# A change to a kernel

A Trainium2 kernel in raw Bass. Each change is traced through the code before it is run; then its result is given, and at the end why.

## The inputs

From the reference program:

~~~python
kernel_name = 'mk_gps_d2_gnn_r16_1be55d'
~~~

The reference program's inputs, by name, type and shape:

~~~text
x: float32 [625, 768]
src: int32 [10000]
dst: int32 [10000]
edge_type_8: int32 [10000]
L0_gnn_W1: float32 [8, 768, 768]
L0_gnn_root1: float32 [768, 768]
L0_gnn_b1: float32 [768]
L0_gnn_W2: float32 [8, 768, 768]
L0_gnn_root2: float32 [768, 768]
L0_gnn_b2: float32 [768]
L0_mix_W_qkv: float32 [768, 2304]
L0_mix_b_qkv: float32 [2304]
L0_mix_W_proj: float32 [768, 768]
L0_mix_b_proj: float32 [768]
L0_mix_random_features: float32 [256, 64]
L0_ffn_Wg: float32 [768, 8]
L0_ffn_bg: float32 [8]
L0_ffn_W1: float32 [8, 768, 192]
L0_ffn_b1: float32 [8, 192]
L0_ffn_W2: float32 [8, 192, 384]
L0_ffn_b2: float32 [8, 384]
L0_ffn_W3: float32 [8, 384, 768]
L0_ffn_b3: float32 [8, 768]
L1_gnn_W1: float32 [768, 1024]
L1_gnn_a_src1: float32 [4, 256]
L1_gnn_a_dst1: float32 [4, 256]
L1_gnn_b1: float32 [1024]
L1_gnn_g1: float32 [1024]
L1_gnn_be1: float32 [1024]
L1_gnn_Wr1: float32 [768, 1024]
L1_gnn_br1: float32 [1024]
L1_gnn_W2: float32 [1024, 768]
L1_gnn_a_src2: float32 [1, 768]
L1_gnn_a_dst2: float32 [1, 768]
L1_gnn_b2: float32 [768]
L1_gnn_g2: float32 [768]
L1_gnn_be2: float32 [768]
L1_gnn_Wr2: float32 [1024, 768]
L1_gnn_br2: float32 [768]
L1_mix_w_qkv: float32 [768, 2304]
L1_mix_w_proj: float32 [768, 768]
L1_mix_ln_in_g: float32 [768]
L1_mix_ln_in_b: float32 [768]
L1_mix_ln_out_g: float32 [768]
L1_mix_ln_out_b: float32 [768]
L1_ffn_router_w: float32 [768, 8]
L1_ffn_router_b: float32 [8]
L1_ffn_w1: float32 [8, 768, 1152]
L1_ffn_b1: float32 [8, 1152]
L1_ffn_w2: float32 [8, 1152, 768]
L1_ffn_b2: float32 [8, 768]
~~~

## The kernel

This version passes the check below. Parts that the changes do not touch are left out, as marked.

~~~python
from contextlib import ExitStack
import concourse.bass as bass
from concourse import mybir
F32 = mybir.dt.float32
F32R = mybir.dt.float32r
I32 = mybir.dt.int32
I16 = mybir.dt.int16
U16 = mybir.dt.uint16
U32 = mybir.dt.uint32
BF16 = mybir.dt.bfloat16
ALU = mybir.AluOpType
ACT = mybir.ActivationFunctionType
AX = mybir.AxisListType
ds = bass.ds
P = 128
NODES = 625
TILES = 5
# ... lines 18 to 25 left out
DIM = 768
KD = DIM // P
WCOL = 384
# ... lines 29 to 62 left out
GHEADS, GCOL = 4, 256
GAT1 = GHEADS * GCOL
# ... lines 65 to 79 left out
        self.eng, self.sem, self.before, self.n = eng, sem, 0, 0
# ... lines 81 to 87 left out
        self.before, self.n = self.start + per * i, 0
    def leave(self, times):
        assert self.n == self.per, (self.n, self.per)
        self.before, self.n = self.start + self.per * times, 0
def build(nc, a, out):
    with ExitStack() as ctx:
# ... lines 94 to 111 left out
        product_dram = dram("products", (HALVES, P, TILES * WCOL), F32)
# ... lines 113 to 139 left out
        ps = ctx.enter_context(nc.psum_tensor("banks", [P, 8, BANK], F32))
# ... lines 141 to 244 left out
        junk = [lt(f"junk{s}", [P, GCOL], F32) for s in range(2)]
# ... lines 246 to 248 left out
        with ExitStack() as here:
# ... lines 250 to 252 left out
            XL1 = {s: g12(f"xl_head{s}", [P, TILES, GCOL]) for s in (0, 2)}
            with ExitStack() as last:
                row1 = {n: allocator(last)[0](n + "1_row", [P, GAT1], F32) for n in ("b", "g")}
            XL1[1] = g12("xl_head1", [P, TILES, GCOL])
# ... lines 257 to 329 left out
        unit_ready = sem("unit_ready")
        unit_used = sem("unit_used")
# ... lines 332 to 341 left out
        prod_full = sem("prod_full")
        prod_used = sem("prod_used")
# ... lines 344 to 404 left out
        logit_ready = sem("logit_ready")
        relu_ready = sem("relu_ready")
# ... lines 407 to 410 left out
        xl_done = sem("xl_done")
# ... lines 412 to 421 left out
        o_used = sem("o_used")
# ... lines 423 to 431 left out
        U_XL = [U_MIX1 + 8, U_MIX1 + 8 + 2 * GHEADS]
        U_SKIP = [U_XL[0] + GHEADS, U_XL[1] + DIM // GCOL]
# ... lines 434 to 452 left out
        def unit_places(n):
            seen, table = {}, []
            for u, (l, v, j) in enumerate(UNITS[n]):
# ... lines 456 to 459 left out
                place, times, prior = seen.get((buffer, col), (len(seen), 0, -1))
                table.append((buffer, col, place, times, prior))
                seen[buffer, col] = (place, times + 1, u)
# ... lines 463 to 468 left out
        def t_target(n, l, v, ks):
            if l == 0:
                return at(XT, slice(None), slice(ks[0], ks[-1] + 1), slice(v % 2 * P, (v % 2 + 1) * P))
            return at(hT, slice(0, LAYERS[n][l][1]), slice(H_AT[n][l] + ks[0], H_AT[n][l] + ks[-1] + 1))
# ... lines 473 to 488 left out
        SET = 2 * TILES
# ... lines 490 to 492 left out
        PR_SKIP = [9 * SET, 9 * SET + GHEADS * TILES]
        PR_FFN = [4 * SET, PR_SKIP[1] + DIM // GCOL * TILES]
# ... lines 495 to 501 left out
        GAT = [(GHEADS, 1, KD), (1, DIM // GCOL, GAT1 // P)]
        SKIPS = DIM // GCOL * TILES
# ... lines 504 to 506 left out
        KEY_TILES = [slice(0, 2), slice(2, 4), slice(4, TILES)]
# ... lines 508 to 520 left out
        def mm3(pe, dst, s, m, start, stop, after=None):
            ins = pe.matmul(dst, s[0], m[0], start=start, stop=False)
            if after is not None:
                ins.then_inc(after, 1)
            pe.matmul(dst, s[0], m[1], start=False, stop=False)
            return pe.matmul(dst, s[1], m[0], start=False, stop=stop)
        def at(pair, *idx):
            return pair[0][idx], pair[1][idx]
# ... lines 529 to 538 left out
        def unit_view(slot, k, n, rows=P, col=0):
            return [w[0:rows, col:col + k * n].rearrange("p (k n) -> p k n", k=k) for w in W4[slot]]
# ... lines 541 to 549 left out
        def unit_cols(u):
            return KD * P if U_MIX <= u < U_PROJ else UNIT if u < U_XL[0] else KD * GCOL if u < U_XL[1] else GAT1 // P * GCOL
# ... lines 552 to 554 left out
        def groups_of(kd):
            return [range(c, min(c + 3, kd)) for c in range(0, kd, 3)]
        def chunk_of(g):
            return (XT, g) if g < KD else (XT_more, g - KD)
# ... lines 559 to 566 left out
        def _(sp):
            def load(u, src):
                if not (isinstance(u.n, int) and u.n < 2):
                    sp.wait_ge(unit_ready, u.n - 1)
# ... lines 571 to 656 left out
            for layer in range(2):
                units = DIM // GCOL if layer else GHEADS
                for first, name in ((U_XL, ("L1_gnn_W1", "L1_gnn_W2")), (U_SKIP, ("L1_gnn_Wr1", "L1_gnn_Wr2"))):
                    for c in range(units):
                        load(Unit(first[layer] + c), chunks(a[name[layer]])[:, :, c * GCOL:(c + 1) * GCOL])
# ... lines 662 to 666 left out
        def _(pool):
            def split(u, n, rows=P):
                s = u.slot
                pool.wait_ge(raw_ready[s], u.loads)
                if not (isinstance(u.n, int) and u.n < 2):
                    pool.wait_ge(unit_used, u.n - 1)
                hi, lo = at(W[s], slice(0, rows), slice(0, n))
                pool.tensor_tensor(hi, raw[s][0:rows, 0:n], zero_col[0:rows, :].broadcast_to([rows, n]), ALU.add).then_inc(hi_ready, 1)
                pool.wait_ge(hi_ready, u.n + 1)
                pool.tensor_tensor(lo, raw[s][0:rows, 0:n], f32(hi), ALU.subtract).then_inc(unit_ready, 1)
# ... lines 677 to 708 left out
            pool.wait_ge(unit_ready, U_ROOT2)
            split_rest(U_ROOT2, 1, 2, UNIT)
            split_rest(U_REL[1], RELS, 2, UNIT)
            def expert_rows(n):
                pool.memset(in_bias_f[:, :], 0.0).then_inc(consts, 1)
                pool.iota(iota_e[:, :], [[1, EXPERTS]], base=0, channel_multiplier=0, allow_small_or_imprecise_dtypes=True).then_inc(consts, 1)
                pool.iota(iota_m[:, :], [[1, MORE]], base=0, channel_multiplier=0, allow_small_or_imprecise_dtypes=True).then_inc(consts, 1)
                pool.memset(ones_e[:, :], 1.0).then_inc(consts, 1)
                pool.memset(restart_e[:, :, 1:CHOICES], 1.0).then_inc(consts, 1)
                pool.memset(restart_e[:, :, 0:1], 0.0).then_inc(consts, 1)
                pool.memset(before_e[:, :], 0.0).then_inc(consts, 1)
                pool.iota(iota_p[:, :], [[0, 1]], base=0, channel_multiplier=1, allow_small_or_imprecise_dtypes=True).then_inc(consts, 1)
                pool.memset(is_node[:, :], 0.0).then_inc(consts, 1)
                pool.iota(pad_place[:, :], [[-1, CHOSEN]], base=PAD_FROM + CHOSEN * LAST, channel_multiplier=-CHOSEN,
                          allow_small_or_imprecise_dtypes=True).then_inc(consts, 1)
                pool.wait_ge(consts, 14 + 10 * (n + 1))
                pool.affine_select(out=is_node[:, :], in_=is_node[:, :], compare_op=ALU.is_ge, fill=1.0, base=-LAST,
                                   pattern=[[0, 1]], channel_multiplier=1).then_inc(masks, 1)
                pool.affine_select(out=pad_place[:, :], in_=pad_place[:, :], compare_op=ALU.is_ge, fill=0.0, base=-LAST,
                                   pattern=[[0, CHOSEN]], channel_multiplier=1).then_inc(masks, 1)
                pool.affine_select(out=before_e[:, :], in_=before_e[:, :], compare_op=ALU.is_ge, fill=1.0, base=0,
                                   pattern=[[-1, P]], channel_multiplier=1).then_inc(masks, 1)
                pool.sem_inc(e_lo[n], RAWS)
                pool.wait_ge(cleared, 16)
                pool.wait_ge(placed, 2 * (n + 1))
                for t in range(TILES):
                    for k in range(CHOSEN):
                        j = t * CHOSEN + k
                        pool.indirect_dma_start(out=slot_rows_dram, out_offset=bass.IndirectOffsetOnAxis(ap=place[:, j:j + 1], axis=0),
                                                in_=XE[:, t, :], in_offset=None).then_inc(sent, 16)
                for b in range(2):
                    pool.wait_ge(y_out[n][b], 16 * len(range(b, XSLOTS, 2)))
                for t in range(TILES):
                    for k in range(CHOSEN):
                        j = t * CHOSEN + k
                        pool.indirect_dma_start(out=out_rows[n][k][:, t, :], out_offset=None, in_=slot_out_dram[n],
                                                in_offset=bass.IndirectOffsetOnAxis(ap=place[:, j:j + 1], axis=0)).then_inc(back[t], 16)
            after_phase(pool, 2)
            expert_rows(0)
            def lows(first, units):
                with pool.Fori(0, units // 2) as i:
                    for c in range(2):
                        u = Unit(first + c, i, 2)
                        n = unit_cols(first)
                        hi, lo = at(W[u.slot], slice(None), slice(0, n))
# ... lines 754 to 760 stand in the diff
        @block.scalar
        def _(act):
            def std_of(n):
                act.activation(warm[:, n:n + 1], eps_col[:, :], ACT.Sqrt)
                act.wait_ge(ln_var, TILES * (n + 1))
                act.activation(std[:, :], mv[:, :, 1], ACT.Sqrt, bias=eps_col[:, :]).then_inc(ln_std, 1)
            def transposes_hi(start, kd=KD):
                for t in range(TILES):
                    tile_hi(start, t, kd)
            def tile_hi(start, t, kd=KD):
                for i, ks in enumerate(groups_of(kd)):
                    g = start + t * len(groups_of(kd)) + i
                    (into, k), n = chunk_of(ks[0]), len(ks)
                    act.wait_ge(tr_full, g + 1)
                    act.activation(into[0][:, k:k + n, t * P:(t + 1) * P], ps[:, tr_bank(g), 0:n * P].rearrange("p (k n) -> p k n", k=n),
                                   ACT.Copy).then_inc(tr_hi, 1)
            def unit_hi(n):
                u = Unit(n)
                act.wait_ge(raw_ready[u.slot], u.loads)
                if n >= 2:
                    act.wait_ge(unit_used, n - 1)
                act.activation(W[u.slot][0][:, 0:unit_cols(n)], raw[u.slot][:, 0:unit_cols(n)], ACT.Copy).then_inc(hi_ready, 1)
            def value_hi(j):
                col, t = j // TILES, j % TILES
                act.wait_ge(prod_used, PR_V0 + j + 1)
                act.activation(value_cols(col, t, 0), by_head(v_f[j % 2]), ACT.Copy).then_inc(v_hi, 1)
            for h in range(2):
                act.dma_start(rf2[:, :, h * HEAD0:(h + 1) * HEAD0], a["L0_mix_random_features"].rearrange("(c p) d -> p c d", p=P)).then_inc(rf_in, 16)
            act.dma_start(bias_row[0][:, :], a["L0_mix_b_qkv"][2 * DIM:3 * DIM].partition_broadcast(P)).then_inc(bias_in, 16)
            act.dma_start(bias_row[1][:, :], a["L0_mix_b_proj"].partition_broadcast(P)).then_inc(bias_in, 16)
            act.dma_start(qk_bias[:, :], a["L0_mix_b_qkv"][0:2 * DIM].rearrange("(j p) -> p j", p=P), allow_slow_non_contiguous=True).then_inc(filled, 16)
            act.wait_ge(consts, 9)
            act.dma_start(sorted_dram.rearrange("(p c) o -> p (c o)", p=P), fill_i[:, :]).then_inc(filled, 16)
            act.wait_ge(early_full, 1)
            act.activation(rfT[0][:, :], ps[:, RF_BANK, 0:FEATS], ACT.Copy).then_inc(rf_hi, 1)
            std_of(0)
            unit_hi(U_V)
            transposes_hi(TR_0)
            unit_hi(U_V + 1)
            act.wait_ge(consts, 14)
            act.dma_start(slot_rows_dram.rearrange("(s p) d -> p s d", p=P), zero_row[:, :].unsqueeze(1).broadcast_to([P, XSLOTS, DIM])).then_inc(cleared, 16)
            for j in range(SET):
                value_hi(j)
                if j == TILES + 1:
# ... lines 805 to 851 left out
            def split_hi(u):
                act.wait_ge(raw_ready[u.slot], u.loads)
                act.wait_ge(unit_used, u.n - 1)
# ... lines 855 to 879 left out
            act.wait_ge(prod_used, PR_ROOT1 + SET)
# ... lines 881 to 987 left out
            for n, (rows, start) in enumerate(((Q, PR_Q), (K, PR_K))):
                unit_hi(U_MIX1 + 2 + 2 * n)
                for t in range(TILES):
                    act.wait_ge(prod_used, start + (ROW_DONE[t] if n == 0 else TILES + t + 1))
# ... lines 992 to 1008 left out
            unit_hi(U_XL[0])
            end_phase(act, "act", 4)
            transposes_hi(TR_XN1)
            unit_hi(U_XL[0] + 1)
            def gat(layer):
                heads, units, kd = GAT[layer]
                tiles = heads * TILES
                heads_seen = layer * GHEADS
                seen = heads_seen * TILES
                XL, PT, a_row = ((XL1, PT1, a_row1), (XL2, PT2, a_row2))[layer]
                def xl_chunk(h, u, t):
                    n = (h * units + u) * TILES + t
                    act.wait_ge(xl_full, seen + n + 1)
                    if h >= len(XL):
                        act.wait_ge(o_full, seen + (h - len(XL) + 1) * TILES)
                    act.activation(XL[h % len(XL)][0][:, t, u * GCOL:(u + 1) * GCOL], ps[:, n % 2, 0:GCOL], ACT.Copy).then_inc(xl_hi, 1)
                def weights_hi(g):
                    act.wait_ge(pt_full, seen + g + 1)
                    r = len(PT)
                    if g >= r:
                        act.wait_ge(o_full, seen + g - r + 1)
# ... lines 1030 to 1032 left out
                def output(g):
                    h, t = g // TILES, g % TILES
                    act.wait_ge(o_full, seen + g + 1)
                    act.wait_ge(inv_ready, seen + g + 1)
                    act.activation(wide[:, t, h * GCOL:(h + 1) * GCOL], ps[:, 6 + g % 2, 0:GCOL], ACT.Copy,
                                   scale=g_inv[:, g:g + 1]).then_inc(o_used, 1)
                def exponentials(g):
                    act.wait_ge(e_ready, seen + g + 1)
                    act.activation(g_e[g % 2][:, :], g_e[g % 2][:, :], ACT.Exp, bias=g_low[:, g % 2:g % 2 + 1], scale=-1.0).then_inc(e_exp, 1)
                def positive_part(g):
                    h, t = g // TILES, g % TILES
                    act.wait_ge(row_full, heads_seen + h + 1)
                    if g >= 2:
                        act.wait_ge(logit_ready, seen + g - 1)
                    act.activation(halves(g_relu[g % 2][:, :]), ps[:, 2:4, 0:HALF], ACT.Relu, bias=alpha_pos[h % 2][:, t:t + 1],
                                   scale=1.0 - SLOPE).then_inc(relu_ready, 1)
                for u in range(units):
                    for t in range(TILES):
                        xl_chunk(0, u, t)
                        if u > 0 and t == 0:
                            unit_hi(U_XL[1] + u + 1)
                if layer == 1:
                    unit_hi(U_SKIP[1] + 1)
# ... lines 1056 to 1059 left out
                if layer == 1:
                    act.wait_ge(xl_done, seen + heads * units * TILES)
# ... lines 1062 to 1066 left out
                    unit_hi(U_SKIP[1] + 2)
                    for g in range(tiles):
# ... lines 1069 to 1076 left out
                for g in range(tiles + 4):
                    h, t = g // TILES, g % TILES
                    if 0 <= g - 4 < tiles:
# ... lines 1080 to 1083 left out
                    if h + 1 < heads:
                        xl_chunk(h + 1, 0, t)
                    if 0 <= g - 2 < tiles:
                        weights_hi(g - 2)
                    if g < tiles:
                        exponentials(g)
                    if g + 1 < tiles:
                        positive_part(g + 1)
                    if t == 1 and h < heads:
                        unit_hi(U_XL[0] + 2 + h)
                    if g == tiles - 3:
                        act.wait_ge(xl_done, seen + heads * units * TILES)
                        for k, n in enumerate(("be", "br")):
                            act.dma_start(a_row[k][:, :], a[f"L1_gnn_{n}1"].partition_broadcast(P)).then_inc(late_in[0], 16)
                    if g == tiles - 1:
                        act.activation(warm[:, LN_GAT[0]:LN_GAT[0] + 1], eps_col[:, :], ACT.Sqrt)
                    if g > tiles:
                        tile_std(g - tiles - 1)
                for t in range(3, TILES):
                    tile_std(t)
                unit_hi(U_SKIP[0] + 2)
                unit_hi(U_SKIP[0] + 3)
                unit_hi(U_XL[1])
                transposes_hi(TR_H1, GAT1 // P)
                unit_hi(U_XL[1] + 1)
# ... lines 1109 to 1121 left out
        def _(vec):
# ... lines 1123 to 1151 left out
            def transposes_lo(start, kd=KD):
                for t in range(TILES):
                    tile_lo(start, t, kd)
            def tile_lo(start, t, kd=KD):
                for i, ks in enumerate(groups_of(kd)):
                    g = start + t * len(groups_of(kd)) + i
                    (into, k), n = chunk_of(ks[0]), len(ks)
                    vec.wait_ge(tr_hi, g + 1)
                    hi, lo = at(into, slice(None), slice(k, k + n), slice(t * P, (t + 1) * P))
                    vec.tensor_tensor(lo, ps[:, tr_bank(g), 0:n * P].rearrange("p (k n) -> p k n", k=n), f32(hi), ALU.subtract).then_inc(tr_done, 1)
            def add_products(start, rows, bias=None, units=2, cols=WCOL, first=0):
                for j in range(first * TILES, units * TILES):
# ... lines 1164 to 1166 left out
                    vec.wait_ge(prod_full, g + 1)
                    vec.tensor_tensor(rows[:, t, col], ps[:, g % 8, 0:cols],
                                      rows[:, t, col] if bias is None else bias[:, col], ALU.add).then_inc(prod_used, 1)
            def take_row(start, rows, i):
                c, t = ROW_ORDER[i]
                vec.wait_ge(prod_full, start + i + 1)
                vec.tensor_copy(rows[:, t, wcols(c)], ps[:, (start + i) % 8, 0:WCOL]).then_inc(prod_used, 1)
            def add_row_part(start, rows, i):
                c, t = ROW_ORDER[i]
                vec.wait_ge(prod_full, start + i + 1)
                vec.tensor_tensor(rows[:, t, wcols(c)], ps[:, (start + i) % 8, 0:WCOL], rows[:, t, wcols(c)], ALU.add).then_inc(prod_used, 1)
            def take_products(start, rows):
                for j in range(SET):
                    c, t = j // TILES, j % TILES
                    vec.wait_ge(prod_full, start + j + 1)
                    vec.tensor_copy(rows[:, t, wcols(c)], ps[:, (start + j) % 8, 0:WCOL]).then_inc(prod_used, 1)
# ... lines 1183 to 1197 left out
            def unit_lo(n):
                slot = n % 2
                hi, lo = at(W[slot], slice(None), slice(0, unit_cols(n)))
                vec.wait_ge(hi_ready, n + 1)
                vec.tensor_tensor(lo, raw[slot][:, 0:unit_cols(n)], f32(hi), ALU.subtract).then_inc(unit_ready, 1)
# ... lines 1203 to 1207 left out
            unit_lo(U_V)
# ... lines 1209 to 1215 left out
            unit_lo(U_V + 1)
            def value(j):
                vec.wait_ge(prod_full, PR_V0 + j + 1)
                if j >= 2:
                    vec.wait_ge(v_lo, j - 1)
                vec.tensor_tensor(v_f[j % 2][:, :], ps[:, v_bank(j), 0:WCOL], bias_row[0][:, wcols(j // TILES)], ALU.add).then_inc(prod_used, 1)
# ... lines 1222 to 1253 left out
            unit_lo(U_MIX)
# ... lines 1255 to 1269 left out
            def query_features(j, g):
                half, m = g // 2, g % 2
                hi, lo = at(phi_qT, slice(None), m, slice(None), cols_half(half))
# ... lines 1273 to 1294 left out
            unit_lo(U_MIX + 1)
            for part in kv:
                order.step(vec.memset(f32(part[:, :]), 0.0))
            for j in range(PAIRS):
                for n in range(3):
                    key_features(j, n)
                unit_lo(U_MIX + 2 * j + 2)
# ... lines 1302 to 1305 left out
                unit_lo(U_MIX + 2 * j + 3)
# ... lines 1307 to 1338 left out
            def split_lo(u):
                vec.wait_ge(hi_ready, u.n + 1)
                vec.tensor_tensor(W[u.slot][1][:, :], raw[u.slot][:, :], f32(W[u.slot][0][:, :]), ALU.subtract).then_inc(unit_ready, 1)
# ... lines 1342 to 1403 left out
            vec.wait_ge(prod_used, PR_ROOT2 + SET)
# ... lines 1405 to 1414 left out
            def experts(n):
# ... lines 1416 to 1552 left out
                lows = groups = 0
                def low():
                    nonlocal lows
                    u = lows
                    if u < SPLITS[n]:
                        rows, k, cols = unit_size(n, u)
                        buffer, col, _, _, _ = UNIT_AT[n][u]
                        hi, lo = at(W4[buffer], slice(0, rows), slice(col, col + k * cols))
                        vec.wait_ge(e_hi[n], u + 1)
                        vec.tensor_tensor(lo, RAW4[buffer][0:rows, col:col + k * cols], f32(hi), ALU.subtract).then_inc(e_lo[n], 1)
                        lows += 1
# ... lines 1564 to 1599 left out
                if n == 0:
                    for c in range(2):
                        unit_lo(U_MIX1 + c)
# ... lines 1603 to 1652 left out
            vec.wait_ge(prod_used, PR_V + SET)
# ... lines 1654 to 1683 left out
            def gat(layer):
                heads, units, kd = GAT[layer]
                tiles = heads * TILES
                heads_seen = layer * GHEADS
                seen = heads_seen * TILES
                XL, PT, a_row = ((XL1, PT1, a_row1), (XL2, PT2, a_row2))[layer]
                width = units * GCOL
                def xl_chunk(h, u, t):
                    n = (h * units + u) * TILES + t
                    vec.wait_ge(xl_hi, seen + n + 1)
                    chunk = ps[:, n % 2, 0:GCOL]
                    hi, lo = at(XL[h % len(XL)], slice(None), t, slice(u * GCOL, (u + 1) * GCOL))
                    order.step(vec.tensor_tensor(lo, chunk, f32(hi), ALU.subtract))
                    if n > 0:
                        vec.wait_ge(xl_done, seen + n)
                    for k in range(2):
                        sums = part_of[k][:, t, u:u + 1] if units > 1 else alpha[k][h % 2][:, t:t + 1]
                        col = slice((h * units + u) * GCOL, (h * units + u + 1) * GCOL)
# ... lines 1702 to 1704 left out
                        else:
                            ins.then_inc(xl_done, 1)
                def diagonal(h):
                    vec.wait_ge(xl_done, seen + (h + 1) * units * TILES)
# ... lines 1709 to 1719 left out
                def logits(g):
                    h, t, s = g // TILES, g % TILES, g % 2
                    vec.wait_ge(row_full, heads_seen + h + 1)
                    vec.wait_ge(relu_ready, seen + g + 1)
                    if g >= 2:
                        vec.wait_ge(p_ready, seen + g - 1)
                    e = g_e[s]
                    vec.scalar_tensor_tensor(halves(e[:, :]), ps[:, 2:4, 0:HALF], -SLOPE, halves(g_relu[s][:, :]),
                                             ALU.mult, ALU.subtract).then_inc(logit_ready, 1)
                    vec.wait_ge(logit_ready, seen + g + 1)
                    vec.tensor_tensor_reduce(e[:, :], e[:, :], absent[:, t, :], 1.0, 3e38, ALU.add, ALU.min,
                                             g_low[:, s:s + 1]).then_inc(e_ready, 1)
                def weights(g):
                    vec.wait_ge(e_exp, seen + g + 1)
                    if g >= 2:
                        vec.wait_ge(pt_full, seen + g - 1)
                    vec.scalar_tensor_tensor(g_p[g % 2][:, :], g_e[g % 2][:, :], 1.0, count[:, g % TILES, :], ALU.mult, ALU.mult,
                                             accum_out=g_sum[:, g:g + 1]).then_inc(p_ready, 1)
                def weights_lo(g):
                    vec.wait_ge(pt_hi, seen + g + 1)
# ... lines 1740 to 1746 left out
                for u in range(units):
                    for t in range(TILES):
                        xl_chunk(0, u, t)
                        if u > 0 and t == 0:
                            unit_lo(U_XL[1] + u + 1)
                diagonal(0)
                def skip_add(j):
                    c, t = j // TILES, j % TILES
                    into = X[:, t, c * GCOL:(c + 1) * GCOL]
                    vec.wait_ge(prod_full, PR_SKIP[1] + j + 1)
                    if c > 0:
                        vec.wait_ge(prod_used, PR_SKIP[1] + j - TILES + 1)
                    vec.tensor_tensor(into, into, ps[:, j % 2, 0:GCOL], ALU.add).then_inc(prod_used, 1)
                def output_row(t):
                    row = wide[:, t, 0:DIM].rearrange("p (c n) -> p c n", c=2)
                    vec.wait_ge(o_full, seen + t + 1)
                    vec.wait_ge(inv_ready, seen + t + 1)
                    vec.scalar_tensor_tensor(row, ps[:, 6:8, 0:WCOL], g_inv[:, t:t + 1], bias_row[0][:, :].rearrange("p (c n) -> p c n", c=2),
                                             ALU.mult, ALU.add).then_inc(o_used, 1)
                def norm_row(t):
                    vec.wait_ge(o_used, seen + t + 1)
# ... lines 1768 to 1773 left out
                def add_row(t):
# ... lines 1775 to 1777 left out
                    vec.wait_ge(prod_used, PR_SKIP[1] + SKIP_FIRST + 1 + t)
                    order.step(vec.scalar_tensor_tensor(X[:, t, :], wide[:, t, 0:DIM], rstd[:, t:t + 1], X[:, t, :], ALU.mult, ALU.add))
                    order.wait()
                def residual_stats(t):
                    vec.wait_ge(prod_used, PR_SKIP[1] + SKIPS - TILES + t + 1)
                    row_stats(X, t)
                if layer == 1:
# ... lines 1785 to 1787 left out
                    unit_lo(U_SKIP[1] + 1)
# ... lines 1789 to 1795 left out
                    unit_lo(U_SKIP[1] + 2)
# ... lines 1797 to 1800 left out
                    vec.wait_ge(prod_used, PR_SKIP[1] + SKIP_FIRST)
# ... lines 1802 to 1804 left out
                    skip_add(SKIP_FIRST)
                    for t in range(TILES):
                        output_row(t)
                        if t < FULL:
                            weights_lo(t + 1)
                        if t + 3 < TILES:
                            weights(t + 3)
                        norm_row(t)
                        if t > 0:
                            add_row(t - 1)
                        if SKIP_FIRST + 1 + t < SKIPS:
                            skip_add(SKIP_FIRST + 1 + t)
                        if t >= 3:
                            residual_stats(t - 3)
                    residual_stats(2)
                    for j in range(SKIP_FIRST + 1 + TILES, SKIPS - 1):
                        skip_add(j)
                    residual_stats(3)
                    add_row(FULL)
                    skip_add(SKIPS - 1)
                    residual_stats(FULL)
                    return
                rows, bias, gain = wide, row1["b"], row1["g"]
                def begin(t):
                    vec.wait_ge(o_used, seen + tiles - FULL + t)
                    vec.wait_ge(gat_in[0], 64)
                    order.step(vec.tensor_tensor(rows[:, t, :], rows[:, t, :], bias[:, :], ALU.add))
                    order.wait()
                    row_stats(rows, t, GAT1)
                    order.wait()
                    vec.bn_aggr(mv[:, t, :], stats[:, t, :, :]).then_inc(ln_var, 1)
                    vec.wait_ge(ln_var, TILES * LN_GAT[0] + t + 1)
                    order.step(vec.scalar_tensor_tensor(rows[:, t, :], rows[:, t, :], mv[:, t, 0:1], gain[:, :], ALU.subtract, ALU.mult))
                def finish(t):
                    vec.wait_ge(ln_std, std_count(LN_GAT[0]) + t)
                    order.step(vec.reciprocal(rstd[:, t:t + 1], std[:, t:t + 1]))
                    order.wait()
                    vec.wait_ge(late_in[0], 32)
                    order.step(vec.scalar_tensor_tensor(rows[:, t, :], rows[:, t, :], rstd[:, t:t + 1], a_row[0][:, :], ALU.mult, ALU.add))
                    order.wait()
                def skip_row(j):
                    n = PR_SKIP[0] + j
                    t, cols = j % TILES, slice(j // TILES * GCOL, (j // TILES + 1) * GCOL)
                    mine = rows[:, t, cols]
# ... lines 1849 to 1855 stand in the diff
                        weights_lo(g - 3)
                    if g < tiles:
                        logits(g)
                    if 0 <= g - 1 < tiles:
                        weights(g - 1)
                    if h + 1 < heads:
                        xl_chunk(h + 1, 0, t)
                        if t == FULL:
                            diagonal(h + 1)
                    if g >= tiles:
# ... lines 1866 to 1876 stand in the diff
                for j in range(FULL, heads * TILES):
                    skip_row(j)
                for t in range(TILES):
                    vec.wait_ge(prod_used, PR_SKIP[0] + (heads - 1) * TILES + t + 1)
                    vec.sem_inc(rows_ready, 1)
                transposes_lo(TR_H1, GAT1 // P)
            gat(0)
            end_phase(vec, "vec", 5)
            gat(1)
            end_phase(vec, "vec", 6)
            experts(1)
            for t in range(TILES):
                expert_sums(1, t)
            end_phase(vec, "vec", 7)
        @block.tensor
        def _(pe):
            def transposes(start, src, ready=None, kd=KD):
                g = start
                for t in range(TILES):
                    if ready is not None:
                        pe.wait_ge(rows_ready, ready + t + 1)
                    for ks in groups_of(kd):
                        if g >= 8:
                            pe.wait_ge(tr_done, g - 7)
                        for k in ks:
                            ins = pe.transpose(ps[:, g % 8, (k - ks[0]) * P:(k - ks[0] + 1) * P], src[:, t, k * P:(k + 1) * P], ident[:, :])
                        ins.then_inc(tr_full, 1)
                        g += 1
                return g
            def products(start, first, act_of, kd=KD, units=2, cols=WCOL):
                g = start
                for c in range(units):
                    pe.wait_ge(unit_ready, first + c + 1)
                    w = unit_view((first + c) % 2, kd, cols)
                    for t in range(TILES):
                        if g >= 8:
                            pe.wait_ge(prod_used, g - 7)
                        for k in range(kd):
                            act_t, m = act_of(k)
                            ins = mm3(pe, ps[:, g % 8, 0:cols], at(act_t, slice(None), m, slice(t * P, (t + 1) * P)), at(w, slice(None), k),
                                      k == 0, k == kd - 1, unit_used if c > 0 and t == 0 and k == 0 else None)
                        ins.then_inc(prod_full, 1)
                        g += 1
                used()
            def used(n=1):
                pe.drain().then_inc(unit_used, n)
# ... lines 1923 to 1929 left out
            def values(tiles, c):
                pe.wait_ge(unit_ready, U_V + c + 1)
                w = unit_view((U_V + c) % 2, KD, WCOL)
                for t in tiles:
                    j = c * TILES + t
                    pe.wait_ge(tr_done, TR_0 + max(2 * (t + 1), v_bank(j) + 1 + (8 if v_bank(j) < 2 else 0)))
                    if j >= 8:
                        pe.wait_ge(prod_used, PR_V0 + j - 7)
                    for k in range(KD):
                        act_t, m = chunk_of(k)
                        ins = mm3(pe, ps[:, v_bank(j), 0:WCOL], at(act_t, slice(None), m, slice(t * P, (t + 1) * P)), at(w, slice(None), k), k == 0, k == KD - 1)
                    ins.then_inc(prod_full, 1)
# ... lines 1942 to 1948 left out
            used()
# ... lines 1950 to 1952 left out
            used()
            def projection(n, j, half):
                u = U_MIX + 2 * j + n
                pe.wait_ge(unit_ready, u + 1)
                w = unit_view(u % 2, KD, P)
                for k in range(KD):
                    ins = mm3(pe, ps[:, (K_BANKS, Q_BANKS)[n].start + half, 0:HALF], at(w, slice(None), k), at(XT, slice(None), k, cols_half(half)),
                              k == 0, k == KD - 1)
                ins.then_inc(A_full, 1)
            def heads3(bank, cols, of, by, unit_done):
                for i, (a_of, a_by) in enumerate(((0, 0), (0, 1), (1, 0))):
                    for s in range(2):
                        own = slice(s * HEAD0, (s + 1) * HEAD0)
                        ins = pe.matmul(ps[:, bank.start + s, cols], of[a_of][own], by[a_by][own], start=(i == 0), stop=(i == 2))
                        if unit_done and i == 0 and s == 0:
                            ins.then_inc(unit_used, 1)
                return ins
            def key_features(j, n, unit_done=False):
                tiles = KEY_TILES[n]
                for t in range(tiles.start, tiles.stop):
                    i = t - tiles.start
                    ins = heads3(KEY_BANKS[n], slice(i * FEATS, (i + 1) * FEATS), at(kT, slice(None), slice(t * P, (t + 1) * P)), rfT,
                                 unit_done and i == 0)
                ins.then_inc(B_full, 1)
            def query_features(j, g, unit_done=False):
                half, m = g // 2, g % 2
                heads3(QUERY_BANKS[m], slice(0, HALF), at(rfT, slice(None), slice(m * P, (m + 1) * P)), at(qT, slice(None), cols_half(half)),
                       unit_done).then_inc(C_full, 1)
            def keys_values(j):
                for s in range(2):
                    for t in range(TILES):
                        rows_of = slice(0, LAST if t == FULL else P)
                        for h in range(2):
                            ins = pe.matmul(ps[:, O_BANKS.start, s * FEATS:(s + 1) * FEATS], attnT[s][rows_of, j, t * P:(t + 1) * P],
                                            phi_k[h][rows_of, s, t, :], start=(t == 0 and h == 0), stop=(t == FULL and h == 1))
                            if s == 0 and t == 0 and h == 0:
                                ins.then_inc(unit_used, 1)
                ins.then_inc(B_full, 1)
            def attention(j, half):
                for s in range(2):
                    for m in range(2):
                        ins = mm3(pe, ps[:, O_BANKS.start + half, 0:HALF], at(kv, slice(None), kv_block(s, m)),
                                  at(phi_qT, slice(None), m, s, cols_half(half)), s == 0 and m == 0, s == 1 and m == 1)
                return ins
            pe.transpose(ps[0:1, GROUP_BANK, 0:SLOTS], group_of[0:SLOTS, :], ident[0:SLOTS, 0:SLOTS]).then_inc(early_full, 1)
            pe.wait_ge(prod_used, PR_V0 + 8)
            for half in range(2):
                projection(0, 0, half)
            for j in range(PAIRS):
# ... lines 2002 to 2008 left out
                else:
                    pe.wait_ge(prod_used, PR_V0 + SET)
# ... lines 2011 to 2040 left out
            products(PR_PROJ, U_PROJ, lambda k: (attnT, k))
            end_phase(pe, "pe", 1)
            def part_rows(layer, n, used_before):
                h, t = n // TILES, n % TILES
                unit = U_REL[layer] + h
                if t == 0:
                    pe.wait_ge(unit_ready, unit + 1)
# ... lines 2048 to 2051 left out
                w = unit_view(unit % 2, KD, WCOL)
                for k in range(KD):
                    ins = mm3(pe, ps[:, part_bank(layer, n), 0:WCOL], at(XT, slice(None), k, slice(t * P, (t + 1) * P)), at(w, slice(None), k),
                              k == 0, k == KD - 1, unit_used if used_before and k == 0 else None)
                ins.then_inc(part_full, 1)
            def edge_slot(s, unit_done):
# ... lines 2058 to 2063 left out
                for n in range(2):
                    ins = pe.matmul(ps[:, 2 * (s % 2) + n, 0:HALF], src_hot[k][:, :], dst_hot[k][:, cols_half(n)], start=True, stop=True)
                    if unit_done and n == 0:
                        ins.then_inc(unit_used, 1)
                ins.then_inc(slot_full, 1)
            def means(layer, r, unit_done):
                for c in range(2):
                    for t in range(TILES):
# ... lines 2072 to 2082 left out
                        for src in range(TILES):
                            for part, cols in ((hi, wide_cols), (lo, WCOL)) if src < FULL else ((lo, WCOL), (hi, wide_cols)):
                                begin, end = src == 0 and part is hi, src == FULL and part is hi
                                ins = pe.matmul(ps[:, agg_bank(m), 0:cols], A_r[:, t, src, :], part[:, src, 0:cols], start=begin, stop=end)
                                if unit_done and c == 0 and t == 0 and begin:
                                    ins.then_inc(unit_used, 1)
                        ins.then_inc(agg_full, 1)
            products(PR_ROOT1, U_ROOT1, chunk_of)
            pe.wait_ge(prod_used, PR_ROOT1 + SET)
# ... lines 2092 to 2101 left out
            products(PR_ROOT2, U_ROOT2, chunk_of)
            pe.wait_ge(prod_used, PR_ROOT2 + SET)
# ... lines 2104 to 2108 left out
            def experts(n):
                transposes(TR_FFN[n], XE, ROWS_FFN[n])
                pe.wait_ge(gate_split, n + 1)
                for c in range(2):
                    pe.wait_ge(tr_done, TR_FFN[n] + 2 * -(-(c + 1) * HALF // P))
                    for k in range(KD):
                        ins = mm3(pe, ps[0:EXPERTS, c, 0:HALF], at(gate_w, slice(None), k), at(XT, slice(None), k, cols_half(c)), k == 0, k == KD - 1)
# ... lines 2116 to 2134 left out
                for j in range(2 * TILES):
                    pe.wait_ge(prod_used, PR_FFN[n] + j - 7)
                    c, t = j // TILES, j % TILES
                    pe.matmul(ps[:, (PR_FFN[n] + j) % 8, 0:WCOL], combT[:, t * P:(t + 1) * P], out_b[:, wcols(c)], start=True, stop=True).then_inc(prod_full, 1)
                pe.wait_ge(prod_used, PR_FFN[n] + SET)
# ... lines 2140 to 2167 left out
                def layer(l, v):
# ... lines 2169 to 2179 left out
                    for j in range(parts(n, l)):
# ... lines 2181 to 2183 left out
                        w = unit_view(buffer, per, cols_of, rows, col)
                        if j == 0:
                            pe.wait_ge(t_lo[n], group_of[l, v])
                        for k in range(per):
                            chunk = j * per + k
                            if l == 0:
                                s = at(XT, slice(None), chunk, slice(v % 2 * P, (v % 2 + 1) * P))
                            else:
                                s = at(hT, slice(0, rows), H_AT[n][l] + chunk)
                            for c, (bank, cols, width) in enumerate(banks):
# ... lines 2194 to 2196 left out
                                ins = mm3(pe, ps[:, bank, 0:width], s, at(w, slice(None), k, cols), begin, chunk == k_of - 1,
# ... lines 2198 to 2219 left out
            def rows_products(tr, src, ready, start, first):
# ... lines 2221 to 2230 left out
                def product(i):
                    c, t = ROW_ORDER[i]
                    if t == 0:
                        pe.wait_ge(unit_ready, first + c + 1)
                    pe.wait_ge(tr_done, tr + 2 * (t + 1))
                    pe.wait_ge(prod_used, start + i - 7)
                    w = unit_view((first + c) % 2, KD, WCOL)
                    for k in range(KD):
                        ins = mm3(pe, ps[:, (start + i) % 8, 0:WCOL], at(XT, slice(None), k, slice(t * P, (t + 1) * P)), at(w, slice(None), k),
                                  k == 0, k == KD - 1, unit_used if k == 0 and i == ROW_ORDER.index((0, FULL)) + 1 else None)
                    ins.then_inc(prod_full, 1)
# ... lines 2242 to 2247 left out
                used()
            rows_products(TR_MIX_IN, XM, ROWS_MIX_IN, PR_Q, U_MIX1)
            for n, start in ((1, PR_K), (2, PR_V)):
                products(start, U_MIX1 + 2 * n, chunk_of)
            pe.wait_ge(prod_used, PR_V + SET)
# ... lines 2253 to 2270 left out
            def gat(layer):
                heads, units, kd = GAT[layer]
                tiles = heads * TILES
                heads_seen = layer * GHEADS
                seen = heads_seen * TILES
                XL, PT = ((XL1, PT1), (XL2, PT2))[layer]
                def xl_chunk(h, u, t):
                    n = (h * units + u) * TILES + t
                    unit = U_XL[layer] + h * units + u
                    if t == 0:
                        pe.wait_ge(unit_ready, unit + 1)
                    if n >= 2:
                        pe.wait_ge(xl_done, seen + n - 1)
                    w = unit_view(unit % 2, kd, GCOL)
                    for k in range(kd):
                        act_t, m = chunk_of(k)
                        ins = mm3(pe, ps[:, n % 2, 0:GCOL], at(act_t, slice(None), m, slice(t * P, (t + 1) * P)), at(w, slice(None), k), k == 0, k == kd - 1)
                    ins.then_inc(xl_full, 1)
                    if t == FULL:
                        used()
                def source_row(h):
                    pe.wait_ge(diag_ready, seen + (h + 1) * TILES)
                    if h > 0:
                        pe.wait_ge(logit_ready, seen + h * TILES)
# ... lines 2295 to 2297 left out
                def weights_t(g):
                    pe.wait_ge(p_ready, seen + g + 1)
                    if g > 0:
                        pe.wait_ge(pt_done, seen + g)
                    for t in range(TILES):
                        ins = pe.transpose(ps[:, 4 + t // FULL, (t % FULL) * P:(t % FULL + 1) * P], g_p[g % 2][:, t * P:(t + 1) * P], ident[:, :])
                    ins.then_inc(pt_full, 1)
                def output(g):
                    h = g // TILES
                    pe.wait_ge(pt_done, seen + g + 1)
                    ring = (2, 1)[layer]
                    if g >= ring:
                        pe.wait_ge(o_used, seen + g - ring + 1)
                    cols = (GCOL, WCOL)[layer]
                    for c in range(units * GCOL // cols):
                        for t in range(TILES):
                            ins = mm3(pe, ps[:, 6 + (g % 2 if layer == 0 else c), 0:cols], at(PT[g % len(PT)], slice(None), t),
                                      at(XL[h % len(XL)], slice(None), t, slice(c * cols, (c + 1) * cols)), t == 0, t == FULL)
                    ins.then_inc(o_full, 1)
                for u in range(units):
                    for t in range(TILES):
                        xl_chunk(0, u, t)
                def skip_product(j):
                    c, t = j // TILES, j % TILES
                    unit = U_SKIP[1] + c
                    if t == 0:
                        pe.wait_ge(unit_ready, unit + 1)
                    if j < 2:
                        pe.wait_ge(xl_done, seen + units * TILES)
                    else:
                        pe.wait_ge(prod_used, PR_SKIP[1] + j - 1)
                    w = unit_view(unit % 2, kd, GCOL)
                    for k in range(kd):
                        act_t, m = chunk_of(k)
                        ins = mm3(pe, ps[:, j % 2, 0:GCOL], at(act_t, slice(None), m, slice(t * P, (t + 1) * P)), at(w, slice(None), k), k == 0, k == kd - 1)
                    ins.then_inc(prod_full, 1)
                    if t == FULL:
                        used()
                if layer == 1:
                    for j in range(2):
                        skip_product(j)
                    source_row(0)
                    for j in range(2, SKIP_FIRST):
                        skip_product(j)
                    weights_t(0)
                    for t in range(TILES):
                        skip_product(SKIP_FIRST + t)
                        if t < FULL:
                            weights_t(t + 1)
                        output(t)
# ... lines 2348 to 2353 stand in the diff
                    if h + 1 < heads:
# ... lines 2355 to 2366 stand in the diff
            gat(0)
            end_phase(pe, "pe", 5)
            gat(1)
            end_phase(pe, "pe", 6)
            experts(1)
            end_phase(pe, "pe", 7)
_INPUTS = ['x', 'src', 'dst', 'edge_type_8', 'L0_gnn_W1', 'L0_gnn_root1', 'L0_gnn_b1', 'L0_gnn_W2', 'L0_gnn_root2', 'L0_gnn_b2',
           'L0_mix_W_qkv', 'L0_mix_b_qkv', 'L0_mix_W_proj', 'L0_mix_b_proj', 'L0_mix_random_features',
           'L0_ffn_Wg', 'L0_ffn_bg', 'L0_ffn_W1', 'L0_ffn_b1', 'L0_ffn_W2', 'L0_ffn_b2', 'L0_ffn_W3', 'L0_ffn_b3',
           'L1_gnn_W1', 'L1_gnn_a_src1', 'L1_gnn_a_dst1', 'L1_gnn_b1', 'L1_gnn_g1', 'L1_gnn_be1', 'L1_gnn_Wr1', 'L1_gnn_br1',
           'L1_gnn_W2', 'L1_gnn_a_src2', 'L1_gnn_a_dst2', 'L1_gnn_b2', 'L1_gnn_g2', 'L1_gnn_be2', 'L1_gnn_Wr2', 'L1_gnn_br2',
           'L1_mix_w_qkv', 'L1_mix_w_proj', 'L1_mix_ln_in_g', 'L1_mix_ln_in_b', 'L1_mix_ln_out_g', 'L1_mix_ln_out_b',
           'L1_ffn_router_w', 'L1_ffn_router_b', 'L1_ffn_w1', 'L1_ffn_b1', 'L1_ffn_w2', 'L1_ffn_b2']
def kernel(**inputs):
    import numpy as np
    import concourse.bacc as bacc
    from concourse.bass_utils import run_bass_kernel_spmd
    nc = bacc.Bacc("TRN2", target_bir_lowering=False, num_devices=1)
    arrays, views = {}, {}
    for name in _INPUTS:
        arrays[name + "_in"] = np.ascontiguousarray(inputs[name])
        views[name] = nc.dram_tensor(name + "_in", arrays[name + "_in"].shape, mybir.dt.from_np(arrays[name + "_in"].dtype), kind="ExternalInput").ap()
    result = nc.dram_tensor("rows_out", (NODES, DIM), F32, kind="ExternalOutput").ap()
    build(nc, views, result)
    got = run_bass_kernel_spmd(nc, [arrays], core_ids=[0])
    return got.results[0]["rows_out"]
~~~

## The check

Each version is built for the chip and then run in the instruction-level simulator with its race detector on. The run must end, and the outputs must be finite and agree with the reference within bounds. A version can fail by a data race, a semaphore race, a deadlock, NaN or inf, wrong values, a read of memory that it has not written, or a refusal by the build. The simulator fills memory that was never written with NaN and refuses most reads of bytes that still belong to an earlier tile.

## Change 1, to the kernel above

~~~diff
--- before.py
+++ after.py
@@ -754,7 +754,9 @@
                         pool.wait_ge(hi_ready, u.n + 1)
                         pool.tensor_tensor(lo, raw[u.slot][:, 0:n], f32(hi), ALU.subtract).then_inc(unit_ready, 1)
             lows(U_MIX1 + 2, 6)
-            lows(U_XL[0], 2 * GHEADS)
+            lows(U_XL[0], 2)
+            pool.wait_ge(unit_ready, U_SKIP[0] + 2)
+            lows(U_SKIP[0] + 2, 2)
             lows(U_XL[1], 2)
             after_phase(pool, 6)
             expert_rows(1)
@@ -1849,7 +1851,7 @@
                     order.step(vec.scalar_tensor_tensor(mine, mine, 0.0, a_row[1][:, cols], ALU.max, ALU.add))
                     order.wait()
                     vec.wait_ge(prod_full, n + 1)
-                    vec.tensor_tensor(mine, mine, ps[:, n % 8, 0:GCOL], ALU.add).then_inc(prod_used, 1)
+                    vec.tensor_tensor(mine, mine, ps[:, j % 8, 0:GCOL], ALU.add).then_inc(prod_used, 1)
                 for g in range(tiles + 3):
                     h, t = g // TILES, g % TILES
                     if 0 <= g - 3 < tiles:
@@ -1866,11 +1868,16 @@
                         begin(g - tiles)
                     if g > tiles:
                         finish(g - tiles - 1)
+                    if h < heads and t == 2:
+                        if h == 0:
+                            vec.wait_ge(unit_ready, U_XL[0] + 2)
+                        unit_lo(U_XL[0] + 2 + h)
                 begin(3)
+                skip_row(0)
                 finish(2)
+                skip_row(1)
                 begin(FULL)
-                for j in range(3):
-                    skip_row(j)
+                skip_row(2)
                 finish(3)
                 skip_row(3)
                 finish(FULL)
@@ -2348,6 +2355,23 @@
                     for j in range(SKIP_FIRST + TILES, SKIPS):
                         skip_product(j)
                     return
+                def skip_product_1(j):
+                    n, c, t = PR_SKIP[0] + j, j // TILES, j % TILES
+                    if t == 0:
+                        pe.wait_ge(unit_ready, U_SKIP[0] + c + 1)
+                    if j == 0:
+                        pe.wait_ge(xl_done, seen + tiles)
+                    if j == 2:
+                        pe.wait_ge(logit_ready, seen + tiles)
+                    if j == 4:
+                        pe.wait_ge(o_used, seen + tiles)
+                    pe.wait_ge(prod_used, n - 7)
+                    w = unit_view((U_SKIP[0] + c) % 2, kd, GCOL)
+                    for k in range(kd):
+                        act_t, m = chunk_of(k)
+                        ins = mm3(pe, ps[:, j % 8, 0:GCOL], at(act_t, slice(None), m, slice(t * P, (t + 1) * P)), at(w, slice(None), k),
+                                  k == 0, k == kd - 1, unit_used if c > 0 and t == 0 and k == 0 else None)
+                    ins.then_inc(prod_full, 1)
                 source_row(0)
                 for g in range(tiles + 3):
                     h, t = g // TILES, g % TILES
@@ -2355,12 +2379,17 @@
                         xl_chunk(h + 1, 0, t)
                     if 0 <= g - 2 < tiles:
                         weights_t(g - 2)
+                    if g == tiles + 2:
+                        skip_product_1(3)
                     if 0 <= g - 3 < tiles:
                         output(g - 3)
                     if h + 1 < heads and t == FULL:
                         source_row(h + 1)
-                pe.wait_ge(o_used, seen + tiles)
-                products(PR_SKIP[0], U_SKIP[0], chunk_of, kd, heads, GCOL)
+                    if g >= tiles - 1 and g < tiles + 2:
+                        skip_product_1(g - tiles + 1)
+                for j in range(4, heads * TILES):
+                    skip_product_1(j)
+                used()
                 pe.wait_ge(prod_used, PR_SKIP[0] + heads * TILES)
                 transposes(TR_H1, wide, ROWS_H1, GAT1 // P)
                 pe.wait_ge(tr_done, TR_H1 + 3 * TILES)
~~~

### Trace

1. The hunks, in order.
   - Pool: `lows(U_XL[0], 2 * GHEADS)` becomes `lows(U_XL[0], 2)`, a wait on `unit_ready`, then `lows(U_SKIP[0] + 2, 2)`.
   - Vector `skip_row`: the bank read goes from `n % 8` to `j % 8`.
   - Vector `gat(0)` loop: `unit_lo(U_XL[0] + 2 + h)` at t == 2, with a `unit_ready` wait for h == 0. The tail interleaves `skip_row(0..2)` with `finish` and `begin`.
   - Tensor: new `skip_product_1` on banks `j % 8`, waiting on `xl_done`, `logit_ready`, `o_used`, `prod_used`.
   - Tensor loop: calls for j = 0..2 at g = 19, 20, 21 and for j = 3 at g = 22. The tail runs j = 4..19 and `used()` in place of `products`.

2. Unit coverage. Write X for `U_XL[0]`. Then `U_SKIP[0]` = X+4 and `U_XL[1]` = X+8. The old pool call made the lows of X..X+7. The new pool calls make X, X+1, then X+6, X+7, and the kept call makes X+8, X+9. Vector has h = 0..3 at g = 2, 7, 12, 17, giving X+2..X+5. For g = 20..22, h = 4, so `h < heads` is false. Each unit has exactly one low half and one `unit_ready` increment.

3. Can the two engines' increments on `unit_ready` be mistaken for each other? Vector waits for `U_XL[0] + 2`, so pool's X and X+1 are complete before vector adds X+3. Its next three increments come from the same in-order engine. Pool waits for `U_SKIP[0] + 2` = X+6, which needs all four vector increments, before it adds X+7. Every threshold names one sequence of increments.

4. Data for the moved lows. `unit_lo` waits `hi_ready, n + 1`; ACT's `unit_hi` increments it after waiting `raw_ready` and `unit_used, n - 1`. The raw bytes, the high half and the freedom of W's slot therefore all reach vector through `hi_ready`. SP reloads a raw slot only after `unit_ready, u.n - 1`: the load of X+4 needs X+3, meaning vector's read of X+2's raw is over. Shapes: `unit_cols` gives KD * GCOL = 1536 columns for X..X+7, and the slot is n % 2, matching `unit_view`.

5. Does vector block on ACT in a cycle? At g = 2 vector needs `hi_ready` X+3, from ACT at g = 1 (t == 1). ACT needs `unit_used` X+1, given by PE's `used()` after head 0's chunks, before the loop. At g = 7, ACT at g = 6 needs `unit_used` X+2, from PE at g = 4. At g = 12, ACT at g = 11 needs X+3, from PE at g = 9. At g = 17, ACT at g = 16 needs X+4, from PE at g = 14. In each case ACT's earlier work at that g (exponentials of g, positive part of g+1) needs only vector's logits already issued, or its previous logits. PE takes X+2 at g = 5 and X+3 at g = 10, after vector's g = 2 and g = 7. No circle forms.

6. Banks 0 and 1, j = 0 and 1. The last users are the xl chunks n = 18, 19. ACT reads give `xl_hi`, vector waits on that, then reads, and finally increments `xl_done`. The wait `xl_done, seen + tiles` = 20 covers all twenty chunks, and the last is made at vector's g = 14. PE's j = 0 follows at g = 19. It needs `unit_ready` X+5, from vector at g = 12. Both banks are free.

7. Banks 2 and 3, j = 2 and 3. `ps[:, 2:4, 0:HALF]` is written by `source_row` and read by ACT's `positive_part` and vector's `logits`. Logits wait `relu_ready, seen + g + 1` and increment `logit_ready` on the very instruction that reads PSUM. `logit_ready` = 20 therefore implies both readers of g = 19 are done. The last `source_row(3)` is at PE's g = 14. j = 3 follows j = 2 on the same PE queue.

8. Banks 4 to 7. Is the wait at j == 4 enough for banks 4 and 5, which hold transposed weights? `output(19)` on PE already waited `pt_done, 20`, issued before j = 4, so the last transposed tile has been split. Banks 6 and 7 are freed by `o_used` = 20, incremented by ACT's reads themselves. j = 4..7 then write 4, 5, 6, 7. The PSUM collision rule in the Trainium skill's PSUM page is by bank and quadrant; these waits cover the whole bank.

9. Ring reuse. `PR_SKIP[0]` = 90. At j = 8, PE waits `prod_used` >= 91, so `skip_row(0)` has read bank 0. At j = 19, it waits 102, so twelve rows are used, j = 0..11, and bank 3's earlier user j = 11 is done. The first eight waits need at most 90, complete from earlier phases. Vector reads `j % 8`, the same bank, after `prod_full, n + 1`.

10. Release of units. `products` increments `unit_used` at the first matmul of c = 1, 2, 3 and once in `used()`, four in all. The new function does so at j = 5, 10, 15 and at the end, also four. The skill's TensorE page states matmuls complete in program order, so the first increment of a new unit means the previous unit's matmuls are over.

11. Tail progress. ACT's `unit_hi(U_SKIP[0] + 2)` waits `unit_used` X+5, from j = 5. j = 5 waits `unit_ready` X+6, already made at vector's g = 17. Pool then makes X+7 and j = 10 can start. Its first matmul gives `unit_used` X+6, ACT makes the high half of X+7, pool its low, and j = 15 starts. Finally j = 15 frees the slot for X+8.

12. Does vector's new tail circle with PE? `skip_row(0)` and `skip_row(1)` come before `begin(FULL)`, which needs `o_used` 20 and hence PE's `output(19)`. PE issued j = 0 and 1 at g = 19, 20, before it. j = 2 and 3 wait only on logits finished at g = 19 and on old `prod_used` counts. `finish(2)` needs ACT's `tile_std(2)` at g = 23, after `output(19)`, and PE reaches that without vector's tail. `begin(3)` needs `o_used` 19. j = 8 needs `skip_row(0)` only.

13. Row contents. `skip_row(0)` needs `finish(0)`, done at g = 21; `skip_row(1)` needs `finish(1)`, g = 22; `skip_row(2)` follows `finish(2)` and `skip_row(3)` follows `finish(3)`. Each `finish` ends in `order.wait()`, so the skill's same-engine stale-read hazard on VectorE is closed. `begin` ends in a step without a wait, but its row is next read in a `finish` after that `finish`'s own `order.wait()`. The number of order steps is unchanged.

14. After the products, PE waits `prod_used` 110 before the `TR_H1` transposes, so every bank is drained whatever the new numbering. Operands are legal: vector subtracts in SBUF as in its other units, and PE takes 256 columns in one bank.

15. The riskiest access is PE's early write of bank 2 at g = 21 beside the attention pipeline. The `logit_ready, seen + tiles` wait, with the `relu_ready` wait inside `logits`, closes it. No fault stands from the printed lines; the forecast is that the version passes.

Verdict before the run: it passes the check (chance of passing: 90 in 100).

### Result

The version passed the check. It also gave the right result on a Trainium2 chip.

## Why change 1 passed

A near version failed with a data race:

~~~text
PsumBankConflict: PSUM bank conflict (core 0): PE WRITE(banks) and the earlier Activation READ(banks) both use PSUM bank 2, partitions 0-31, and nothing orders them: the earlier instruction is Activation instruction #927 and engine PE is only synchronized with Activation instructions through #925.
Prior Instruction I-4510 : ACT Activation wait:S[logit_ready]>=18 out=[dt.float32@att_relu1_set:[[640, 128], [1, 640]]] in=[dt.float32@banks_set+1024:[[4096, 128], [512, 2], [1, 320]], dt.float32@alpha_pos1_set+4:[[5, 128], [1, 1]], 0.8, 0] func=ActivationFunctionType.Relu  update:S[relu_ready]++1
[cut]
~~~

From that version to this one:

~~~diff
--- before.py
+++ after.py
@@ -1852,5 +1852,5 @@
                     order.wait()
                     vec.wait_ge(prod_full, n + 1)
-                    vec.tensor_tensor(mine, mine, ps[:, n % 8, 0:GCOL], ALU.add).then_inc(prod_used, 1)
+                    vec.tensor_tensor(mine, mine, ps[:, j % 8, 0:GCOL], ALU.add).then_inc(prod_used, 1)
                 for g in range(tiles + 3):
                     h, t = g // TILES, g % TILES
@@ -2370,5 +2370,5 @@
                     for k in range(kd):
                         act_t, m = chunk_of(k)
-                        ins = mm3(pe, ps[:, n % 8, 0:GCOL], at(act_t, slice(None), m, slice(t * P, (t + 1) * P)), at(w, slice(None), k),
+                        ins = mm3(pe, ps[:, j % 8, 0:GCOL], at(act_t, slice(None), m, slice(t * P, (t + 1) * P)), at(w, slice(None), k),
                                   k == 0, k == kd - 1, unit_used if c > 0 and t == 0 and k == 0 else None)
                     ins.then_inc(prod_full, 1)
~~~

The easiest place to break is the first skip tile, which PE issues at g = 19 while the last logits (g = 19) may still be in ACT and Vector. From the code, `PR_SKIP[0]` = 9 * SET = 90. In the near version `n % 8` sent j = 0 to bank 90 % 8 = 2, but j = 0 waits only `xl_done`, its weights and an old `prod_used` count.

Bank 2 is half of `ps[:, 2:4, 0:HALF]`. The message names its reader: the Relu into `att_relu1` waiting `logit_ready` >= 18, which is `positive_part(19)`. PE was synchronized with Activation only through #925; that read is #927.

With `j % 8` in both PE's write and Vector's read, j = 0 and 1 use banks 0 and 1, which `pe.wait_ge(xl_done, seen + tiles)` guards. j = 2 and 3 use banks 2 and 3 after `pe.wait_ge(logit_ready, seen + tiles)`. That twentieth increment sits on the Vector instruction reading the banks, itself behind `relu_ready`, so both readers are done. j = 6 and 7 wait `o_used` 20.

The deciding rule is the message's: two engines on one bank and quadrant must be ordered. The Trainium skill's PSUM page says the same of the chip. The chip run of this version was right; the near version on a chip was not run.

The trace in hindsight. The forecast was right. Steps 6 and 7 decided it: they pair banks 0 and 1 with `xl_done`, and banks 2 and 3 with `logit_ready`, the pairing that the near version lost. Step 5 is false in "needs only vector's logits already issued": `positive_part` also waits `row_full`, which is raised on a line left out, presumably in PE's `source_row`. Its list of ACT's earlier work also omits `xl_chunk` and `weights_hi`, with their `xl_full`, `pt_full` and `o_full` waits. No circle follows, since PE raises these earlier. The other numbers recount, among them 90, 91, 102 and 110. Steps 6 and 8 rest partly on left-out lines: `ins.then_inc(xl_done, 1)` is printed, but the lines that make its `ins` are not, and no increment of `pt_done` is printed. The pass shows no race there under the checker.

To carry over. When products are moved forward into a phase that still uses PSUM, compute each tile's real bank from its start index, here 90 % 8 = 2, and check that the wait before that tile covers that bank's last readers on every engine.
